# Two-part single-pass reduction of the k squared norms, sharing the q path's upper and lower buffers, with the matching reordering on the engines

A Trainium2 kernel in raw Bass, reviewed for correctness before it was run.

## The reference

~~~python
import numpy as np
import jax
import jax.numpy as jnp
def _softmax(x, axis=-1):
    return jax.nn.softmax(x, axis=axis)
def _gelu(x):
    return jax.nn.gelu(x, approximate=True)
def _silu(x):
    return jax.nn.silu(x)
def _sigmoid(x):
    return jax.nn.sigmoid(x)
def _layernorm(x, axis=-1, eps=1e-05):
    m = jnp.mean(x, axis=axis, keepdims=True)
    v = jnp.var(x, axis=axis, keepdims=True)
    return (x - m) / jnp.sqrt(v + eps)
def _scatter_add(tgt, idx, src, axis=0):
    return tgt.at[idx].add(src)
def _segment_sum(src, seg, n):
    return jax.ops.segment_sum(src, seg, n)
kernel_name = 'mk_seq_preln_d1_jaxref_r8_18ed53'
def setup_inputs(seed: int=0):
    np.random.seed(seed)
    _w = jnp.asarray
    def _L0_attn_setup():
        import jax, jax.numpy as jnp
        import numpy as np
        import math
        D_MODEL = 128
        NUM_HEADS = 16
        key = jax.random.key(seed)
        k1, k2, k3 = jax.random.split(key, 3)
        B, S = (2, 256)
        x = jax.random.normal(k1, (B, S, D_MODEL), dtype=jnp.float32)
        W_kqv = jax.random.normal(k2, (D_MODEL, 3 * D_MODEL), dtype=jnp.float32) * (1.0 / math.sqrt(D_MODEL))
        m = jax.random.normal(k3, (NUM_HEADS, 1, 1), dtype=jnp.float32)
        return {'x': x, 'W_kqv': W_kqv, 'm': m}
    _L0_attn_in = _L0_attn_setup()
    def _L0_ffn_setup():
        import jax, jax.numpy as jnp
        import numpy as np
        DIM = 128
        DEPTH = 6
        HEADS = 16
        DIM_HEAD = 64
        WINDOW = 32
        INNER = HEADS * DIM_HEAD
        DIM_INNER = int(DIM * 4 * 2 / 3)
        QK_SCALE = 8.0
        def shift_tokens(t):
            a, s = jnp.split(t, 2, -1)
            s = jnp.pad(s, ((0, 0), (1, 0), (0, 0)))[:, :-1]
            return jnp.concatenate([a, s], -1)
        def l2norm(t):
            return t / jnp.maximum(jnp.linalg.norm(t, axis=-1, keepdims=True), 1e-12)
        def rotate_half(x):
            x1, x2 = jnp.split(x, 2, -1)
            return jnp.concatenate([-x2, x1], -1)
        def rotary_tables(n):
            half = jnp.arange(0, DIM_HEAD, 2, dtype=jnp.float32)
            inv_freq = 1.0 / 10000.0 ** (half / DIM_HEAD)
            t = jnp.arange(n, dtype=jnp.float32)
            freqs = t[:, None] * inv_freq[None, :]
            freqs = jnp.concatenate([freqs, freqs], -1)
            base_scale = (half + 0.4 * DIM_HEAD) / (1.4 * DIM_HEAD)
            power = (t - n // 2) / (WINDOW // 2)
            scale = base_scale[None, :] ** power[:, None]
            scale = jnp.concatenate([scale, scale], -1)
            return (freqs, scale)
        def local_attention(q, k, v):
            b, h, n, d = q.shape
            w = WINDOW
            nw = n // w
            bq = q.reshape(b, h, nw, w, d)
            bk = k.reshape(b, h, nw, w, d)
            bv = v.reshape(b, h, nw, w, d)
            def look(t):
                p = jnp.pad(t, ((0, 0), (0, 0), (1, 0), (0, 0), (0, 0)))
                return jnp.concatenate([p[:, :, :nw], p[:, :, 1:]], axis=3)
            bk2, bv2 = (look(bk), look(bv))
            seq = jnp.arange(n).reshape(nw, w)
            seq_p = jnp.pad(seq, ((1, 0), (0, 0)), constant_values=-1)
            jt = jnp.concatenate([seq_p[:nw], seq_p[1:]], axis=1)
            it = seq[:, :, None]
            jb = jt[:, None, :]
            mask = (it < jb) | (it > jb + w) | (jb == -1)
            sim = jnp.einsum('bhwie,bhwje->bhwij', bq, bk2) * QK_SCALE
            sim = jnp.where(mask, -jnp.finfo(sim.dtype).max, sim)
            attn = jax.nn.softmax(sim, -1)
            out = jnp.einsum('bhwij,bhwje->bhwie', attn, bv2)
            return out.reshape(b, h, n, d)
        def attn_layer(x, Wqkv, qs, ksc, Wo):
            b, n, _ = x.shape
            qkv = x @ Wqkv
            q, k, v = jnp.split(qkv, 3, -1)
            sh = lambda t: t.reshape(b, n, HEADS, DIM_HEAD).transpose(0, 2, 1, 3)
            q, k, v = (sh(q), sh(k), sh(v))
            q = l2norm(q) * qs
            k = l2norm(k) * ksc
            freqs, scale = rotary_tables(n)
            cos, sin = (jnp.cos(freqs), jnp.sin(freqs))
            q = q * cos * scale + rotate_half(q) * sin * scale
            inv = 1.0 / scale
            k = k * cos * inv + rotate_half(k) * sin * inv
            out = local_attention(q, k, v)
            out = out.transpose(0, 2, 1, 3).reshape(b, n, INNER)
            return out @ Wo
        def ffn_layer(x, g, bln, W1, b1, W2, b2):
            mu = x.mean(-1, keepdims=True)
            var = ((x - mu) ** 2).mean(-1, keepdims=True)
            xn = (x - mu) / jnp.sqrt(var + 1e-05) * g + bln
            hg = xn @ W1 + b1
            a, gate = jnp.split(hg, 2, -1)
            return a * jax.nn.gelu(gate, approximate=False) @ W2 + b2
        key = jax.random.key(seed)
        ks = jax.random.split(key, 8)
        B, N = (2, 256)
        init = lambda k, shape: jax.random.normal(k, shape, jnp.float32) * 0.02
        return {'x': jax.random.normal(ks[0], (B, N, DIM), jnp.float32), 'Wqkv': init(ks[1], (DEPTH, DIM, 3 * INNER)), 'q_scale': jnp.ones((DEPTH, DIM_HEAD), jnp.float32), 'k_scale': jnp.ones((DEPTH, DIM_HEAD), jnp.float32), 'Wo': init(ks[2], (DEPTH, INNER, DIM)), 'ln_g': jnp.ones((DEPTH, DIM), jnp.float32), 'ln_b': jnp.zeros((DEPTH, DIM), jnp.float32), 'W1': init(ks[3], (DEPTH, DIM, 2 * DIM_INNER)), 'b1': jnp.zeros((DEPTH, 2 * DIM_INNER), jnp.float32), 'W2': init(ks[4], (DEPTH, DIM_INNER, DIM)), 'b2': jnp.zeros((DEPTH, DIM), jnp.float32)}
    _L0_ffn_in = _L0_ffn_setup()
    _d = {'L0_attn_x': _L0_attn_in['x'], 'L0_attn_W_kqv': _L0_attn_in['W_kqv'], 'L0_attn_m': _L0_attn_in['m'], 'L0_ffn_Wqkv': _L0_ffn_in['Wqkv'], 'L0_ffn_q_scale': _L0_ffn_in['q_scale'], 'L0_ffn_k_scale': _L0_ffn_in['k_scale'], 'L0_ffn_Wo': _L0_ffn_in['Wo'], 'L0_ffn_ln_g': _L0_ffn_in['ln_g'], 'L0_ffn_ln_b': _L0_ffn_in['ln_b'], 'L0_ffn_W1': _L0_ffn_in['W1'], 'L0_ffn_b1': _L0_ffn_in['b1'], 'L0_ffn_W2': _L0_ffn_in['W2'], 'L0_ffn_b2': _L0_ffn_in['b2']}
    _x0 = _d['L0_attn_x']
    _d['L0_attn_x'] = jax.random.normal(jax.random.fold_in(jax.random.key(seed), 1), (4, 512, 128), dtype=_x0.dtype)
    del _x0
    return _d
def reference(L0_attn_x, L0_attn_W_kqv, L0_attn_m, L0_ffn_Wqkv, L0_ffn_q_scale, L0_ffn_k_scale, L0_ffn_Wo, L0_ffn_ln_g, L0_ffn_ln_b, L0_ffn_W1, L0_ffn_b1, L0_ffn_W2, L0_ffn_b2):
    def _L0_attn_ref(x, W_kqv, m):
        import jax, jax.numpy as jnp
        import numpy as np
        import math
        D_MODEL = 128
        NUM_HEADS = 16
        B, S, D = x.shape
        H = NUM_HEADS
        hd = D // H
        scale = math.sqrt(D)
        kqv = x @ W_kqv
        k, q, v = jnp.split(kqv, 3, axis=-1)
        q = q.reshape(B, S, H, hd)
        k = k.reshape(B, S, H, hd)
        v = v.reshape(B, S, H, hd)
        rel = (jnp.arange(S)[None, :] - jnp.arange(S)[:, None]).astype(x.dtype)
        bias = m[None, :, :, :] * rel[None, None, :, :]
        score = jnp.einsum('bqhd,bkhd->bhqk', q, k) / scale + bias
        causal = jnp.tril(jnp.ones((S, S), dtype=bool))
        score = jnp.where(causal[None, None, :, :], score, -jnp.inf)
        attn = jax.nn.softmax(score, axis=-1)
        out = jnp.einsum('bhqk,bkhd->bqhd', attn, v).reshape(B, S, D)
        return out
    def _L0_ffn_ref(x, Wqkv, q_scale, k_scale, Wo, ln_g, ln_b, W1, b1, W2, b2):
        import jax, jax.numpy as jnp
        import numpy as np
        DIM = 128
        DEPTH = 6
        HEADS = 16
        DIM_HEAD = 64
        WINDOW = 32
        INNER = HEADS * DIM_HEAD
        DIM_INNER = int(DIM * 4 * 2 / 3)
        QK_SCALE = 8.0
        def shift_tokens(t):
            a, s = jnp.split(t, 2, -1)
            s = jnp.pad(s, ((0, 0), (1, 0), (0, 0)))[:, :-1]
            return jnp.concatenate([a, s], -1)
        def l2norm(t):
            return t / jnp.maximum(jnp.linalg.norm(t, axis=-1, keepdims=True), 1e-12)
        def rotate_half(x):
            x1, x2 = jnp.split(x, 2, -1)
            return jnp.concatenate([-x2, x1], -1)
        def rotary_tables(n):
            half = jnp.arange(0, DIM_HEAD, 2, dtype=jnp.float32)
            inv_freq = 1.0 / 10000.0 ** (half / DIM_HEAD)
            t = jnp.arange(n, dtype=jnp.float32)
            freqs = t[:, None] * inv_freq[None, :]
            freqs = jnp.concatenate([freqs, freqs], -1)
            base_scale = (half + 0.4 * DIM_HEAD) / (1.4 * DIM_HEAD)
            power = (t - n // 2) / (WINDOW // 2)
            scale = base_scale[None, :] ** power[:, None]
            scale = jnp.concatenate([scale, scale], -1)
            return (freqs, scale)
        def local_attention(q, k, v):
            b, h, n, d = q.shape
            w = WINDOW
            nw = n // w
            bq = q.reshape(b, h, nw, w, d)
            bk = k.reshape(b, h, nw, w, d)
            bv = v.reshape(b, h, nw, w, d)
            def look(t):
                p = jnp.pad(t, ((0, 0), (0, 0), (1, 0), (0, 0), (0, 0)))
                return jnp.concatenate([p[:, :, :nw], p[:, :, 1:]], axis=3)
            bk2, bv2 = (look(bk), look(bv))
            seq = jnp.arange(n).reshape(nw, w)
            seq_p = jnp.pad(seq, ((1, 0), (0, 0)), constant_values=-1)
            jt = jnp.concatenate([seq_p[:nw], seq_p[1:]], axis=1)
            it = seq[:, :, None]
            jb = jt[:, None, :]
            mask = (it < jb) | (it > jb + w) | (jb == -1)
            sim = jnp.einsum('bhwie,bhwje->bhwij', bq, bk2) * QK_SCALE
            sim = jnp.where(mask, -jnp.finfo(sim.dtype).max, sim)
            attn = jax.nn.softmax(sim, -1)
            out = jnp.einsum('bhwij,bhwje->bhwie', attn, bv2)
            return out.reshape(b, h, n, d)
        def attn_layer(x, Wqkv, qs, ksc, Wo):
            b, n, _ = x.shape
            qkv = x @ Wqkv
            q, k, v = jnp.split(qkv, 3, -1)
            sh = lambda t: t.reshape(b, n, HEADS, DIM_HEAD).transpose(0, 2, 1, 3)
            q, k, v = (sh(q), sh(k), sh(v))
            q = l2norm(q) * qs
            k = l2norm(k) * ksc
            freqs, scale = rotary_tables(n)
            cos, sin = (jnp.cos(freqs), jnp.sin(freqs))
            q = q * cos * scale + rotate_half(q) * sin * scale
            inv = 1.0 / scale
            k = k * cos * inv + rotate_half(k) * sin * inv
            out = local_attention(q, k, v)
            out = out.transpose(0, 2, 1, 3).reshape(b, n, INNER)
            return out @ Wo
        def ffn_layer(x, g, bln, W1, b1, W2, b2):
            mu = x.mean(-1, keepdims=True)
            var = ((x - mu) ** 2).mean(-1, keepdims=True)
            xn = (x - mu) / jnp.sqrt(var + 1e-05) * g + bln
            hg = xn @ W1 + b1
            a, gate = jnp.split(hg, 2, -1)
            return a * jax.nn.gelu(gate, approximate=False) @ W2 + b2
        for i in range(DEPTH):
            x = attn_layer(shift_tokens(x), Wqkv[i], q_scale[i], k_scale[i], Wo[i]) + x
            x = ffn_layer(shift_tokens(x), ln_g[i], ln_b[i], W1[i], b1[i], W2[i], b2[i]) + x
        return x
    x = L0_attn_x
    x = x + _L0_attn_ref(_layernorm(x, axis=-1), L0_attn_W_kqv, L0_attn_m)
    x = x + _L0_ffn_ref(_layernorm(x, axis=-1), L0_ffn_Wqkv, L0_ffn_q_scale, L0_ffn_k_scale, L0_ffn_Wo, L0_ffn_ln_g, L0_ffn_ln_b, L0_ffn_W1, L0_ffn_b1, L0_ffn_W2, L0_ffn_b2)
    return x
_drawn_inputs = setup_inputs
def setup_inputs(seed=0):
    import zlib
    import numpy as np
    out = dict(_drawn_inputs(seed))
    spreads = {'L0_ffn_q_scale': (1.0, 0.6),
     'L0_ffn_k_scale': (1.0, 0.6),
     'L0_ffn_ln_g': (1.0, 0.6),
     'L0_ffn_ln_b': (0.0, 0.8),
     'L0_ffn_b1': (0.0, 0.8),
     'L0_ffn_b2': (0.0, 0.1)}
    factors = {'L0_ffn_W1': 3.916, 'L0_ffn_W2': 3.829}
    for name, (base, spread) in spreads.items():
        noise = np.random.default_rng([zlib.crc32(name.encode()), seed]).standard_normal(out[name].shape)
        drawn = base * np.exp(spread * noise) if base else spread * noise
        out[name] = jnp.asarray(drawn.astype(out[name].dtype))
    for name, factor in factors.items():
        out[name] = (out[name] * factor).astype(out[name].dtype)
    return out
~~~

## The kernel before

This version passed the check below.

Parts that the change does not touch are left out, as marked.

~~~python
from contextlib import ExitStack
import numpy as np
import concourse.bass as bass
from concourse import mybir
F32 = mybir.dt.float32
F32R = mybir.dt.float32r
BF16 = mybir.dt.bfloat16
ALU = mybir.AluOpType
ACT = mybir.ActivationFunctionType
AX_X = mybir.AxisListType.X
P = 128
SEQS, TOK, D = 4, 512, 128
CHUNKS = TOK // P
HEADS = 16
GLOBAL_DIM = D // HEADS
GROUP = 4
SLOT = P // GROUP
MAX_ROW = 3 * GLOBAL_DIM + 4
GROUPS = SEQS * GROUP
STEPS = 2 * CHUNKS
DEPTH = 6
DIM_HEAD = 64
INNER = HEADS * DIM_HEAD
PAIRS = INNER // P
WINDOW = 32
QK_SCALE = 8.0
HALF_P = P // 2
REACH = HALF_P + WINDOW
NEAR = CHUNKS * REACH
TILES = 2 * CHUNKS
GPB = HEADS // GROUP
HALF_HEAD = DIM_HEAD // 2
FFN = int(D * 4 * 2 / 3)
FFN_TILES = [(j * P, min(P, FFN - j * P)) for j in range(-(-FFN // P))]
NF = len(FFN_TILES)
BODIES = DEPTH * SEQS
LN_EPS = 1e-5
MASKED = -1e30
NORM_SHIFT = 20
NORM_CAP = 1e12
LN_EXP = "natural_log_exp_and_others"
V_HALF = CHUNKS
Q_PARTS = 3
V_W = 2
EXTRA = {(2, 0): 79, (2, 1): 1, (3, 0): 1, (3, 1): 1, (4, 0): 1, (4, 1): 1, (5, 0): 1, (5, 1): 1, (6, 0): 1, (6, 1): 1, (7, 0): 1, (7, 1): 1, (8, 0): 1, (8, 1): 1, (9, 0): 1, (9, 1): 1, (10, 0): 1, (10, 1): 1, (11, 0): 1, (11, 1): 1, (12, 0): 1, (12, 1): 1, (13, 0): 1, (13, 1): 1, (14, 0): 1, (14, 1): 1, (15, 0): 1, (15, 1): 1}
def rotary_constants():
    half = np.arange(0, DIM_HEAD, 2, dtype=np.float32)
    inv_freq = (1.0 / np.float32(10000.0) ** (half / DIM_HEAD)).astype(np.float32)
    t = np.arange(TOK, dtype=np.float32)
    freqs = t[:, None] * inv_freq[None, :]
    freqs = np.concatenate([freqs, freqs], -1)
    base = ((half + np.float32(0.4 * DIM_HEAD)) / np.float32(1.4 * DIM_HEAD)).astype(np.float32)
    power = ((t - TOK // 2) / np.float32(WINDOW // 2)).astype(np.float32)
    scale = base[None, :] ** power[:, None]
    scale = np.concatenate([scale, scale], -1).astype(np.float32)
    inv = np.float32(1.0) / scale
    tables = [np.cos(freqs) * scale * np.float32(QK_SCALE), np.sin(freqs) * scale * np.float32(QK_SCALE),
              np.cos(freqs) * inv, np.sin(freqs) * inv]
    return np.stack([np.tile(x[:, 0:HALF_HEAD].T, (GROUP, 1)) for x in tables], 1).astype(np.float32)
def shape_constants():
# ... lines 61 to 65 left out
    near = np.tile(np.where(seen, 0.0, MASKED), (1, CHUNKS))
    first = near.copy()
    first[:, 0:WINDOW] = MASKED
    def by_rows(a):
        return np.tile(a.reshape(2, WINDOW, -1).transpose(1, 0, 2).reshape(WINDOW, -1), (GROUP, 1))
    masks = np.concatenate([by_rows(np.eye(HALF_P)), by_rows(first), by_rows(near), np.eye(P)], 1).astype(np.float32)
    strips = [np.tile(a.reshape(GROUP, SLOT, P).transpose(1, 0, 2).reshape(SLOT, -1), (GROUP, 1))
# ... lines 73 to 95 left out
LOW_Q, LOW_K, SIGN_Q, SIGN_K, M_HI_Q, M_LO_Q, M_HI_K, M_LO_K, C_EPS, C_TINY, C_SHIFT, C_ZERO = range(12)
def build_program(nc, x, w_kqv, m, w_qkv, q_scale, k_scale, w_o, ln_g, ln_b, w_1, b_1, w_2, b_2,
                  rotary, masks, blocks, wide, out):
    with ExitStack() as ctx:
        def sb(name, shape, dt=F32):
            return ctx.enter_context(nc.sbuf_tensor(name, shape, dt))
        def sem(name):
            return ctx.enter_context(nc.semaphore(name))
        ring = [ctx.enter_context(nc.psum_tensor(f"ring{i}", [P, 2, 512], F32)) for i in range(4)]
# ... lines 105 to 228 left out
        a_s2 = sem("g_scores_by_key")
        a_exp = sem("g_exp_ready")
        a_o = sem("g_attended_global")
        a_og = sem("g_group_out")
        a_ot = sem("g_group_turned")
        a_inv = sem("g_sums_inverted")
        a_oe = sem("g_heads_normed")
        a_x1 = sem("g_x_residual")
        a_yt = sem("g_y_turned")
        a_state = sem("g_state_ready")
        s_xin = sem("x_in_loaded")
        s_xs = sem("xs_ready")
        s_xhi = sem("xs_hi_written")
        s_p = [sem("q_proj"), sem("k_proj")]
        s_sq = [sem("q_squared"), sem("k_squared")]
        s_ss = [sem("q_squares_summed_and_parted"), sem("k_squares_summed")]
        s_lt = [sem("q_layer_tables"), sem("k_layer_tables")]
        s_tab = [sem("q_times_tables"), sem("k_times_tables")]
        s_rot = [sem("q_rotated"), sem("k_rotated")]
        s_n2 = [sem("q_norm2"), sem("k_norm2")]
        s_ln = [sem("q_ln"), sem("k_ln")]
        s_r = [sem("q_rnorm"), sem("k_rnorm")]
        s_fin = [sem("q_final"), sem("k_final")]
        s_v = sem("v_proj")
        s_ve = sem("v_out")
        s_s = sem("scores_for_max")
        s_mx = sem("max_ready")
        s_tm = sem("max_turned")
        s_nm = sem("max_row_ready")
        s_st = sem("turned_scores")
        s_e = sem("probs_ready")
# ... lines 260 to 287 left out
        O_BANK, TURN_BANK = bank[6], bank[7]
# ... lines 289 to 296 left out
        RING = ring_order()
        PLACE = {step: at for at, step in enumerate(RING)}
# ... lines 299 to 310 left out
        TURNS = turn_order()
        NORMS = [x for x in TURNS if x[0] in "xy"]
# ... lines 313 to 316 left out
        def _(sp):
# ... lines 318 to 349 left out
            def load_input(g, s, ready=None):
# ... lines 351 to 356 left out
                sp.dma_start(x_in[HALF_P:P, 1:TOK], state[HALF_P:P, s * TOK:(s + 1) * TOK - 1]).then_inc(s_xin, 16)
            def body(g, s, l_rest=None, l_w2=None, l_next=None, first=False, last=False):
                if l_rest is not None:
                    sp.wait_ge(f_x, g - 1)
# ... lines 361 to 397 left out
            load_input(0, 0, 1)
            def layer(l, first=False, last=False):
                body(SEQS * l, 0, l_rest=None if first else l, first=first)
                body(SEQS * l + 1, 1, l_w2=None if first else l, first=first)
# ... lines 402 to 413 left out
        PARAM_LOADS = 1 + 4 * GROUP + 3 + 2 * NF
        CONST_LOADS = 4 + 4
        @block.gpsimd
        def _(pool):
# ... lines 418 to 438 left out
            def sum_squares(n, i):
                pool.wait_ge(s_sq[i], n + 1)
                if not (isinstance(n, int) and n == 0):
                    pool.wait_ge(s_n2[i], n)
                pool.tensor_tensor(sq_sum[:, i, :], sq[:, i, 0, :], sq[:, i, 1, :], ALU.add).then_inc(s_ss[i], 1)
            def rotate(n, i, x):
                pool.wait_ge(s_tab[i], n + 1)
                rot = pool.tensor_tensor(rotated[:, i, x, :], by_cos[:, i, x, :], by_sin[:, i, 1 - x, :], ALU.add)
                if x == 1:
# ... lines 448 to 455 left out
            HALF = D // 2
# ... lines 457 to 465 left out
            def split_w1(l):
# ... lines 467 to 472 left out
                pool.wait_ge(p_w1, l + 1)
                pool.tensor_tensor(w1_lo[:], w1_raw[:], w1_hi[:].bitcast(F32), ALU.subtract).then_inc(s_w1s, 1)
            def body(g, age=2, l_next=None, last=False):
                for grp in range(GPB):
                    n = GPB * g + grp
# ... lines 478 to 503 left out
            rotary(0)
            def layer(l, first=False, last=False):
                body(SEQS * l, age=0 if first else 2)
                body(SEQS * l + 1, age=1 if first else 2)
# ... lines 508 to 516 left out
        def _(pe):
            def three(dst, lhs, rhs, stop=True):
                (lh, ll), (rh, rl) = lhs, rhs
                pe.matmul(dst, lh, rh, start=True, stop=False)
# ... lines 521 to 550 left out
            def project_group(g, k):
# ... lines 552 to 558 left out
                pe.matmul(TURN_BANK[:], (wq_pad, wk_pad)[k][:, grp * P:(grp + 1) * P], xn_t[s % 2][:],
                          start=True, stop=True).then_inc(a_proj, 1)
            def scores_by_query(g, i):
                c, pair = divmod(i, 2)
# ... lines 563 to 691 left out
            def max_banks_free(n, g, grp, age):
                if not (isinstance(n, int) and n == 0):
                    pe.wait_ge(s_lns, n)
                if grp == 1:
# ... lines 696 to 699 left out
                if grp == 2 and age > 1:
                    pe.wait_ge(f_he, NF * g - NF - 1)
            def keys_banks_free(n, g, grp, age, nxt):
                if grp == 0:
                    pe.wait_ge(s_ve, V_HALF * (2 * g + 1) + 1)
                if grp == 1:
                    pe.wait_ge(s_ve, V_HALF * (2 * g + 1) + 3)
                if grp == 2 and age > 1:
                    pe.wait_ge(f_he, NF * g - NF)
                if grp == 3 and nxt:
                    pe.wait_ge(s_ve, V_HALF * (2 * g + 2) + 2)
            def project(n, g, grp, i, parts=(0, 1)):
                if i == 0:
                    pe.wait_ge(s_w, PAIRS * (g // SEQS) + 2 * grp + 2)
                    if grp == 0:
                        pe.wait_ge(s_xs, g + 1)
                for x in parts:
                    mm = three(ring[2 + i][:, x, :], (wqk_hi[:, i, grp, x, :], wqk_lo[:, i, grp, x, :]), (xs_hi, xs_lo))
                if 1 in parts:
                    mm.then_inc(s_p[i], 1)
            def norm2_q(n):
                pe.wait_ge(s_tab[0], n + 1)
                pe.wait_ge(s_ss[0], Q_PARTS * n + 3)
                pe.matmul(bank[4], ones_r[:], ss_hi[:], start=True, stop=False)
                pe.matmul(bank[4], ones_r[:], ss_lo[:], start=False, stop=True).then_inc(s_n2[0], 1)
            def norm2_k(n):
                pe.wait_ge(s_tab[1], n + 1)
                pe.wait_ge(s_ss[1], n + 1)
                pe.matmul(bank[6], head_ones, sq_sum[:, 1, :], start=True, stop=True).then_inc(s_n2[1], 1)
            def value_tile(g, half_, c, b):
                if c == 0:
                    pe.wait_ge(s_w, PAIRS * (g // SEQS) + PAIRS // 2 * (half_ + 1))
                at = slice(half_ * INNER // 2, (half_ + 1) * INNER // 2)
                lhs = (xs_hi[:, c * P:(c + 1) * P], xs_lo[:, c * P:(c + 1) * P])
                three(bank[b], lhs, (wv_hi[:, at], wv_lo[:, at])).then_inc(s_v, 1)
            def upper_half(ap):
                return ap.bitcast(BF16)[:, 1::2]
            def max_scores(n):
                pe.wait_ge(s_fin[0], n + 1)
                pe.wait_ge(s_fin[1], n + 1)
                for b in range(2):
                    for e in range(2):
                        for r in range(GROUP):
                            pe.matmul(max_bank[r][half(e), 0:NEAR], eye_half[head_rows(r), b, :],
                                      (near_first, near_mask)[e][head_rows(r), b, :], start=(b == 0), stop=False)
                for c in range(CHUNKS):
                    for x in range(2):
                        for e in range(2):
                            for r in range(GROUP):
                                at = HALF_P * (2 * c + e)
                                mm = pe.matmul(max_bank[r][half(e), c * REACH:(c + 1) * REACH],
                                               upper_half(q_fin[head_rows(r), x, at:at + HALF_P]),
                                               upper_half(k_fin[head_rows(r), x, at:at + REACH]), start=False,
                                               stop=(c == CHUNKS - 1 and x == 1))
                mm.then_inc(s_s, 1)
            def turn_max(n):
                pe.wait_ge(s_mx, 2 * n + 2)
                for c in range(CHUNKS):
                    mm = pe.matmul(bank[7][:, c * P:(c + 1) * P], neg_max[:, c, :], eye16, start=True, stop=True)
                mm.then_inc(s_tm, 1)
            def turned_scores(n, chunks):
                if chunks[0] == 0:
                    for b in range(2):
                        for e in range(2):
                            for r in range(GROUP):
                                pe.matmul(bank[r][half(e), 0:NEAR], eye_half[head_rows(r), b, :],
                                          near_mask[head_rows(r), b, :], start=(b == 0), stop=False)
                for c in chunks:
                    for x in range(2):
                        for e in range(2):
                            for r in range(GROUP):
                                at = HALF_P * (2 * c + e)
                                pe.matmul(bank[r][half(e), c * REACH:(c + 1) * REACH],
                                          k_fin[head_rows(r), x, WINDOW + at:WINDOW + at + HALF_P],
                                          q_fin[head_rows(r), x, at:at + REACH], start=False, stop=False)
# ... lines 775 to 822 left out
            def mean(f):
                pe.wait_ge(f_sh, f + 1)
                pe.matmul(bank[5], mean_w, x_sh[:], start=True, stop=True).then_inc(f_mean, 1)
            def var(f):
                pe.wait_ge(f_sq, f + 1)
                pe.matmul(bank[5], mean_w, sq_f[:], start=True, stop=True).then_inc(f_var, 1)
            def up(f, i):
                l = f // SEQS
# ... lines 831 to 847 left out
            def body(g, age=2, last=False):
                f, old = g - 1, g - 2
                for grp in range(GPB):
                    n = GPB * g + grp
                    nxt = not (last and grp == GPB - 1)
                    gn, grp_n = (g, grp + 1) if grp + 1 < GPB else (g + 1, 0)
                    max_banks_free(n, g, grp, age)
                    max_scores(n)
                    if nxt:
                        q_bank_free(n + 1, g, grp, age)
                        project(n + 1, gn, grp_n, 0)
# ... lines 859 to 863 left out
                    if grp == 2 and age > 1:
                        up(old, 5)
                    if grp == 3 and nxt:
                        value_tile(g + 1, 0, 1, 6)
                    turn_max(n)
                    if not (isinstance(n, int) and n == 0):
                        pe.wait_ge(s_nrm, n)
                    turned_scores(n, (0, 1))
                    if nxt:
                        keys_banks_free(n, g, grp, age, nxt)
                        project(n + 1, gn, grp_n, 1, parts=(0,))
                        pe.wait_ge(s_nm, n + 1)
                        project(n + 1, gn, grp_n, 1, parts=(1,))
                    turned_scores(n, (2, 3))
                    take_maxima(n)
                    if nxt:
                        pe.wait_ge(s_tab[0], n + 2)
                    if grp == 0 and age > 1:
                        up(old, 0)
                    if grp == 1 and age > 0:
                        mean(f)
                    if grp == 2 and age > 0:
                        var(f)
                    if grp == 3 and nxt:
                        value_tile(g + 1, 0, 2, 5)
                    if nxt:
                        norm2_q(n + 1)
                    attend(n, g, grp, 0)
                    if grp == 0 and age > 1:
                        up(old, 1)
                    if nxt:
                        norm2_k(n + 1)
                    if grp == 0 and age > 0:
                        out_proj(f, 1, 0)
                    if grp == 1 and age > 1:
                        up(old, 3)
                    attend(n, g, grp, 1)
                    if grp == 0:
                        if age > 1:
                            pe.wait_ge(s_ln[0], n + 2)
                            up(old, 2)
                        if age > 0:
                            out_proj(f, 1, 1)
                    if grp == 1 and age > 1:
                        up(old, 4)
                    if grp == 2 and age > 1:
                        pe.wait_ge(f_ln, g)
                        down(old, range(NF))
                    if grp == 3 and nxt:
                        pe.wait_ge(s_ln[0], n + 2)
                        value_tile(g + 1, 0, 3, 4)
                    attend(n, g, grp, 2)
                    if grp == 0:
# ... lines 917 to 926 left out
                    if grp == 3:
                        if nxt:
                            pe.wait_ge(s_ve, V_HALF * (2 * g + 2) + 3)
                        else:
# ... lines 931 to 935 left out
            norm2_q(0)
            norm2_k(0)
            pe.wait_ge(s_tab[0], 1)
            pe.wait_ge(s_ln[0], 1)
            for c, b in enumerate((5, 4, 0, 1)):
# ... lines 941 to 983 left out
        def _(act):
# ... lines 985 to 990 left out
            def turned_x_out(s):
                act.wait_ge(a_xt, s + 1)
                act.activation(xn_t[s % 2][:], TURN_BANK[:], ACT.Copy).then_inc(a_xte, 1)
            def state_out(s):
                act.wait_ge(a_yt, s + 1)
                act.activation(state[:, s * TOK:(s + 1) * TOK], TURN_BANK[:], ACT.Copy).then_inc(a_state, 1)
            def values_out(s):
                act.wait_ge(a_v, s + 1)
# ... lines 999 to 1019 left out
            def group_out(g):
                act.wait_ge(a_o, CHUNKS * (g + 1))
                if g > 0:
                    act.wait_ge(a_ot, g)
                act.activation(o_group[:], O_BANK[:], ACT.Copy).then_inc(a_og, 1)
            act.preload_act_table_set(LN_EXP)
            act.wait_ge(s_const, 16 * CONST_LOADS)
# ... lines 1027 to 1054 left out
                if grp == 0 and s + 1 < SEQS:
                    rstd_of("x", s + 1)
                if grp == 1 and s > 0:
                    rstd_of("y", s - 1)
            state_out(SEQS - 1)
            def layer_tables(l, i):
                if not (isinstance(l, int) and l == 0):
                    act.wait_ge(s_tab[i], GPB * SEQS * l)
                for part, x, factor in ((0, 0, 0), (0, 1, 1), (1, 0, 0), (1, 1, 2)):
                    one = act.activation(tabs[:, i, part, x, :], rot_sb[:, 2 * i + part, :], ACT.Identity,
                                         scale=scales[:, i, factor, bass.ds(l, 1)])
                one.then_inc(s_lt[i], 1)
            def square(n, i):
                act.wait_ge(s_p[i], n + 1)
                if not (isinstance(n, int) and n == 0):
                    act.wait_ge(s_ss[i], Q_PARTS * n if i == 0 else n)
                act.activation(sq[:, i, :, :], ring[2 + i][:], ACT.Square).then_inc(s_sq[i], 1)
            def upper_part(n):
                act.wait_ge(s_ss[0], Q_PARTS * n + 1)
                act.activation(ss_hi[:], sq_sum[:, 0, :], ACT.Copy).then_inc(s_ss[0], 1)
            def rnorm(n, i):
                act.wait_ge(s_n2[i], n + 1)
                if not (isinstance(n, int) and n == 0):
                    act.wait_ge(s_fin[i], n)
                act.activation(r_norm[:, i, :], bank[4 + 2 * i], ACT.Ln, bias=const(C_TINY),
                               scale=float(2 ** NORM_SHIFT)).then_inc(s_ln[i], 1)
                act.wait_ge(s_ln[i], n + 1)
                act.activation(r_norm[:, i, :], r_norm[:, i, :], ACT.Exp, bias=const(C_SHIFT), scale=-0.5
                               ).then_inc(s_r[i], 1)
            def value_out(g, half_, c, b):
                if c == 0 and half_ == 1 and not (isinstance(g, int) and g == 0):
                    act.wait_ge(s_o, GPB * g)
                if c == 0 and half_ == 0 and not (isinstance(g, int) and g == 0):
                    act.wait_ge(s_o, GPB * g - GPB // 2)
                act.wait_ge(s_v, V_HALF * (2 * g + half_) + c + 1)
                act.activation(v_sb[:, c, half_ * INNER // 2:(half_ + 1) * INNER // 2], bank[b], ACT.Copy
                               ).then_inc(s_ve, 1)
            def max_row(n):
                act.wait_ge(s_tm, n + 1)
                if not (isinstance(n, int) and n == 0):
                    act.wait_ge(s_st, n)
                act.activation(neg_row[:, 0:TOK], bank[7], ACT.Copy).then_inc(s_nm, 1)
            def exps(n):
                act.wait_ge(s_st, n + 1)
                if not (isinstance(n, int) and n == 0):
                    act.wait_ge(s_o, n)
                for pair in range(2):
                    act.activation(probs_t[:, 2 * pair:2 * pair + 2, :], ring[pair][:, :, 0:NEAR], ACT.Exp
                                   ).then_inc(s_e, 1)
            def invert_sums(n):
                act.wait_ge(s_sums, n + 1)
                if not (isinstance(n, int) and n == 0):
                    act.wait_ge(s_nrm, n)
                act.activation(inv_sums[:], bank[2], ACT.Ln).then_inc(s_lns, 1)
                act.wait_ge(s_lns, n + 1)
                act.activation(inv_sums[:], inv_sums[:], ACT.Exp, scale=-1.0).then_inc(s_sum, 1)
# ... lines 1111 to 1113 left out
            def rstd_ffn(f):
                act.wait_ge(f_var, f + 1)
                act.activation(rstd_f, bank[5], ACT.Ln, bias=const(C_EPS)).then_inc(f_ln, 1)
                act.wait_ge(f_ln, f + 1)
                act.activation(rstd_f, rstd_f, ACT.Exp, scale=-0.5).then_inc(f_rstd, 1)
            def gelus(f):
                l = f // SEQS
                act.preload_act_table(ACT.Gelu)
                for i, b in ((0, 5), (1, 3), (2, 4)):
                    n = FFN_TILES[i][1]
                    act.wait_ge(f_h, 2 * NF * f + i + 1)
                    act.activation(gates[0:n, i, :], bank[b][0:n, :], ACT.Gelu, bias=b1_sb[0:n, i, bass.ds(l, 1)]
                                   ).then_inc(f_gelu, 1)
            def body(g, age=2, l_next=None, last=False):
                f, old = g - 1, g - 2
                for grp in range(GPB):
                    n = GPB * g + grp
                    nxt = not (last and grp == GPB - 1)
                    if nxt:
                        square(n + 1, 0)
                    if grp == 0:
                        value_out(g, 1, 0, 6)
                    if grp == 1:
                        value_out(g, 1, 2, 6)
                    if grp == 3 and nxt:
                        value_out(g + 1, 0, 1, 6)
                    max_row(n)
                    if nxt:
                        upper_part(n + 1)
                        square(n + 1, 1)
                    exps(n)
                    if nxt:
                        rnorm(n + 1, 0)
                    if grp == 2 and age > 0:
                        rstd_ffn(f)
                    if grp == 3 and nxt:
                        value_out(g + 1, 0, 2, 5)
                    if nxt:
                        rnorm(n + 1, 1)
                    invert_sums(n)
                    if grp == 0 and age > 1:
                        gelus(old)
                    if grp == 0:
                        value_out(g, 1, 1, 5)
                        if age > 1:
                            act.preload_act_table_set(LN_EXP)
                    if grp == 1 and age > 0:
                        square_f(f)
                    if grp == 1:
                        value_out(g, 1, 3, 4)
                    if grp == 2 and l_next is not None:
                        layer_tables(l_next, 0)
                    if grp == 2 and not last:
                        value_out(g + 1, 0, 0, 4)
                    if grp == 2 and l_next is not None:
                        layer_tables(l_next, 1)
                    if grp == 3 and nxt:
                        value_out(g + 1, 0, 3, 4)
            act.wait_ge(v0, 23)
            for i in range(2):
                layer_tables(0, i)
            for i in range(2):
                square(0, i)
            upper_part(0)
            for i in range(2):
                rnorm(0, i)
            for c, b in enumerate((5, 4, 0, 1)):
                value_out(0, 0, c, b)
            def layer(l, first=False, last=False):
                body(SEQS * l, age=0 if first else 2)
                body(SEQS * l + 1, age=1 if first else 2)
                body(SEQS * l + 2)
                body(SEQS * l + SEQS - 1, l_next=None if last else l + 1, last=last)
            layer(0, first=True)
            with act.Fori(1, DEPTH - 1) as l:
                layer(l)
            layer(DEPTH - 1, last=True)
            gelus(BODIES - 2)
            act.preload_act_table_set(LN_EXP)
# ... lines 1193 to 1196 left out
        def _(dve):
# ... lines 1198 to 1205 left out
            dve.tensor_copy(blocks_sb[:].rearrange("p a b c -> p (a b c)"), blocks_raw)
            dve.tensor_copy(ones_r[:], head_ones)
            dve.tensor_copy(mask_sb[:], mask_raw).then_inc(v0, 1)
            n = GLOBAL_DIM
# ... lines 1210 to 1214 left out
            dve.wait_ge(v0, 12)
            dve.tensor_tensor(m_lo, m_col[:], m_round[:].bitcast(F32), ALU.subtract).then_inc(v0, 1)
            dve.wait_ge(v0, 13)
            for slots in v_slots[0] + v_slots[1]:
# ... lines 1219 to 1260 left out
            def query_max(g, i):
# ... lines 1262 to 1264 left out
                dve.tensor_reduce(row_max[:, g % 2, c, at:at + SLOT + 1:SLOT], ring_pair(1, g, i)[:, :, 0:(c + 1) * P],
                                  AX_X, ALU.max, negate=True).then_inc(a_max, 1)
            def max_into_rows(g):
                dve.wait_ge(a_tn, g + 1)
# ... lines 1269 to 1316 left out
            HALF = D // 2
            dve.memset(x_in[HALF:P, 0:1], 0.0).then_inc(v0, 1)
            dve.memset(x_sh[HALF:P, 0:1], 0.0).then_inc(v0, 1)
            dve.memset(q_fin[:, :, TOK:], 0.0).then_inc(v0, 1)
            dve.memset(k_fin[:, :, 0:WINDOW], 0.0).then_inc(v0, 1)
            dve.tensor_scalar(scales[:, :, 2, :], scales[:, :, 1, :], -1.0, None, ALU.mult).then_inc(v0, 1)
            dve.wait_ge(v0, 23)
            dve.memset(scratch[:, 0:1], 0.0).then_inc(f_x, 1)
            def times_tables(n, l, i):
                dve.wait_ge(s_sq[i], n + 1)
                if l is not None:
                    dve.wait_ge(s_lt[i], l + 1)
                if not (isinstance(n, int) and n == 0):
                    dve.wait_ge(s_rot[i], n)
                    dve.wait_ge(s_fin[i], n)
                dve.tensor_tensor(by_cos[:, i, :, :], ring[2 + i][:], tabs[:, i, 0, :, :], ALU.mult)
                dve.tensor_tensor(by_sin[:, i, :, :], ring[2 + i][:], tabs[:, i, 1, :, :], ALU.mult).then_inc(s_tab[i], 1)
            def lower_part(n):
                dve.wait_ge(s_ss[0], Q_PARTS * n + 2)
                dve.tensor_tensor(ss_lo[:], sq_sum[:, 0, :], ss_hi[:].bitcast(F32), ALU.subtract).then_inc(s_ss[0], 1)
            def final(n, i):
                dve.wait_ge(s_r[i], n + 1)
                dve.wait_ge(s_rot[i], n + 1)
                if not (isinstance(n, int) and n == 0):
                    dve.wait_ge(s_st, n)
                dst = (q_fin[:, :, 0:TOK], k_fin[:, :, WINDOW:])[i]
                dve.scalar_tensor_tensor(out=dst, in0=r_norm[:, i, :].unsqueeze(1).to_broadcast([P, 2, TOK]),
                                         scalar=NORM_CAP, in1=rotated[:, i, :, :],
                                         op0=ALU.min, op1=ALU.mult).then_inc(s_fin[i], 1)
            def maxima(n):
                if not (isinstance(n, int) and n == 0):
                    dve.wait_ge(s_tm, n)
                dve.wait_ge(s_s, n + 1)
                for pair in range(2):
                    at = 2 * pair * SLOT
                    dve.tensor_reduce(neg_max[:, :, at:at + SLOT + 1:SLOT].rearrange("p c h -> p h c"),
                                      max_ring[pair][:, :, 0:NEAR].rearrange("p h (c k) -> p h c k", c=CHUNKS),
                                      AX_X, ALU.max, negate=True).then_inc(s_mx, 1)
            def shifted_input(g):
                dve.wait_ge(s_xin, 32 * (g + 1))
                dve.tensor_copy(xs_hi, x_in[:]).then_inc(s_xhi, 1)
                dve.wait_ge(s_xhi, g + 1)
                dve.tensor_tensor(xs_lo, x_in[:], xs_hi.bitcast(F32), ALU.subtract).then_inc(s_xs, 1)
            def normalise_out(n, grp):
                dve.wait_ge(s_sum, n + 1)
# ... lines 1362 to 1364 left out
            def first_half(g):
                at = (g % SEQS) * TOK
                dve.wait_ge(f_wa, g + 1)
                dve.tensor_tensor(state[:, bass.ds(at, TOK)], bank[5], state[:, bass.ds(at, TOK)], ALU.add
                                  ).then_inc(f_part, 1)
            def mid(f):
                at = (f % SEQS) * TOK
                dve.wait_ge(f_wb, f + 1)
                dve.wait_ge(f_part, f + 1)
                dve.tensor_tensor(state[:, bass.ds(at, TOK)], bank[7], state[:, bass.ds(at, TOK)], ALU.add
                                  ).then_inc(f_mid, 1)
            def centre(f):
                dve.wait_ge(f_mean, f + 1)
                dve.tensor_tensor(x_cen[:], x_sh[:], bank[5], ALU.subtract).then_inc(f_cen, 1)
            def norm_ffn(f):
                l = f // SEQS
# ... lines 1381 to 1387 left out
                dve.scalar_tensor_tensor(out=y_lo, in0=y_f[:], scalar=shift, in1=y_hi.bitcast(F32),
                                         op0=ALU.add, op1=ALU.subtract).then_inc(f_ylo, 1)
            def value(f, j):
                l = f // SEQS
                n = FFN_TILES[j][1]
                dve.wait_ge(f_h, 2 * NF * f + NF + j + 1)
                dve.wait_ge(f_gelu, NF * (f + 1))
                dve.scalar_tensor_tensor(out=gates[0:n, j, :], in0=bank[(7, 3, 6)[j]][0:n, :],
                                         scalar=b1_sb[0:n, NF + j, bass.ds(l, 1)], in1=gates[0:n, j, :],
                                         op0=ALU.add, op1=ALU.mult).then_inc(f_he, 1)
            def residual(f):
# ... lines 1399 to 1401 left out
                dve.wait_ge(f_mid, f + 1)
                dve.scalar_tensor_tensor(out=state[:, bass.ds(at, TOK)], in0=bank[5],
                                         scalar=vecs[:, 2, bass.ds(l, 1)], in1=state[:, bass.ds(at, TOK)],
                                         op0=ALU.add, op1=ALU.add).then_inc(f_x, 1)
            def body(g, age=2, last=False):
                f, old = g - 1, g - 2
                for grp in range(GPB):
                    n = GPB * g + grp
                    nxt = not (last and grp == GPB - 1)
                    l = None if grp + 1 < GPB else (g + 1) // SEQS
                    maxima(n)
                    if grp == 2 and age > 1:
                        value(old, 2)
                    if nxt:
                        times_tables(n + 1, l, 0)
                        lower_part(n + 1)
                        times_tables(n + 1, l, 1)
                    if grp == 2 and not last:
                        dve.wait_ge(s_p[1], GPB * (g + 1))
                        dve.wait_ge(s_v, V_HALF * (2 * g + 2))
                        shifted_input(g + 1)
                    if grp == 1 and age > 0:
                        centre(f)
                    if nxt:
                        final(n + 1, 0)
                    if grp == 1 and age > 1:
                        value(old, 0)
                    if grp == 3 and age > 0:
                        norm_ffn(f)
                    if nxt:
                        final(n + 1, 1)
                    if grp == 0 and age > 0:
                        mid(f)
                    if grp == 1 and age > 1:
                        value(old, 1)
                    if grp == 2 and age > 1:
                        residual(old)
                    normalise_out(n, grp)
                    if grp == 3:
                        first_half(g)
            shifted_input(0)
            times_tables(0, 0, 0)
            lower_part(0)
            times_tables(0, 0, 1)
            for i in range(2):
                final(0, i)
            body(0, age=0)
            body(1, age=1)
            with dve.Fori(2, BODIES - 1) as g:
                body(g)
            body(BODIES - 1, last=True)
            f = BODIES - 1
            mid(f)
            centre(f)
            for j in range(NF):
                value(f - 1, j)
            residual(f - 1)
            norm_ffn(f)
            for j in range(NF):
                value(f, j)
            residual(f)
            for i in range(SEQS * CHUNKS):
                dve.wait_ge(o_t, i // 4 + 1)
                dve.tensor_tensor(x_tok[:, i, :], x_tok[:, i, :], bank[(i // 4) % 2][:, (i % 4) * P:(i % 4 + 1) * P],
                                  ALU.add).then_inc(o_e, 1)
_INS = ['L0_attn_x', 'L0_attn_W_kqv', 'L0_attn_m', 'L0_ffn_Wqkv', 'L0_ffn_q_scale', 'L0_ffn_k_scale', 'L0_ffn_Wo',
        'L0_ffn_ln_g', 'L0_ffn_ln_b', 'L0_ffn_W1', 'L0_ffn_b1', 'L0_ffn_W2', 'L0_ffn_b2']
def kernel(**inputs):
    import concourse.bacc as bacc
    from concourse.bass_utils import run_bass_kernel_spmd
    nc = bacc.Bacc("TRN2", target_bir_lowering=False, num_devices=1)
    arrays, args = {}, []
    masks, blocks, wide = shape_constants()
    host = [(name, np.ascontiguousarray(inputs[name])) for name in _INS]
    host += [("rotary", rotary_constants()), ("masks", masks), ("blocks", blocks), ("wide", wide)]
    for name, a in host:
        arrays[f"in_{name}"] = a
        args.append(nc.dram_tensor(f"in_{name}", a.shape, mybir.dt.from_np(a.dtype), kind="ExternalInput").ap())
    out = nc.dram_tensor("out_0", (SEQS, TOK, D), F32, kind="ExternalOutput").ap()
# ... lines 1481 to 1484 left out
~~~

## The change

The k head norms were summed over partitions by one fp32 matmul of `sq_sum[:, 1, :]` with `head_ones`. This version treats k as q is already treated: ScalarE writes an upper part in `ss_hi`, VectorE writes the remainder in `ss_lo`, and TensorE adds two matmuls against `ones_r` in `bank[6]`. The q and k paths take turns on the same two buffers, under new waits on `s_n2`. `norm2_k` is issued later in the groups where its inputs arrive later, and `EXTRA` is retuned from 79 to 77.

~~~diff
--- before.py
+++ after.py
@@ -39,11 +39,11 @@
 NORM_SHIFT = 20
 NORM_CAP = 1e12
 LN_EXP = "natural_log_exp_and_others"
 V_HALF = CHUNKS
-Q_PARTS = 3
+PARTS = 3
 V_W = 2
-EXTRA = {(2, 0): 79, (2, 1): 1, (3, 0): 1, (3, 1): 1, (4, 0): 1, (4, 1): 1, (5, 0): 1, (5, 1): 1, (6, 0): 1, (6, 1): 1, (7, 0): 1, (7, 1): 1, (8, 0): 1, (8, 1): 1, (9, 0): 1, (9, 1): 1, (10, 0): 1, (10, 1): 1, (11, 0): 1, (11, 1): 1, (12, 0): 1, (12, 1): 1, (13, 0): 1, (13, 1): 1, (14, 0): 1, (14, 1): 1, (15, 0): 1, (15, 1): 1}
+EXTRA = {(2, 0): 77, (2, 1): 1, (3, 0): 1, (3, 1): 1, (4, 0): 1, (4, 1): 1, (5, 0): 1, (5, 1): 1, (6, 0): 1, (6, 1): 1, (7, 0): 1, (7, 1): 1, (8, 0): 1, (8, 1): 1, (9, 0): 1, (9, 1): 1, (10, 0): 1, (10, 1): 1, (11, 0): 1, (11, 1): 1, (12, 0): 1, (12, 1): 1, (13, 0): 1, (13, 1): 1, (14, 0): 1, (14, 1): 1, (15, 0): 1, (15, 1): 1}
 def rotary_constants():
     half = np.arange(0, DIM_HEAD, 2, dtype=np.float32)
     inv_freq = (1.0 / np.float32(10000.0) ** (half / DIM_HEAD)).astype(np.float32)
     t = np.arange(TOK, dtype=np.float32)
@@ -240,9 +240,9 @@
         s_xs = sem("xs_ready")
         s_xhi = sem("xs_hi_written")
         s_p = [sem("q_proj"), sem("k_proj")]
         s_sq = [sem("q_squared"), sem("k_squared")]
-        s_ss = [sem("q_squares_summed_and_parted"), sem("k_squares_summed")]
+        s_ss = [sem("q_squares_summed_and_parted"), sem("k_squares_summed_and_parted")]
         s_lt = [sem("q_layer_tables"), sem("k_layer_tables")]
         s_tab = [sem("q_times_tables"), sem("k_times_tables")]
         s_rot = [sem("q_rotated"), sem("k_rotated")]
         s_n2 = [sem("q_norm2"), sem("k_norm2")]
@@ -718,15 +718,16 @@
                 if 1 in parts:
                     mm.then_inc(s_p[i], 1)
             def norm2_q(n):
                 pe.wait_ge(s_tab[0], n + 1)
-                pe.wait_ge(s_ss[0], Q_PARTS * n + 3)
+                pe.wait_ge(s_ss[0], PARTS * n + 3)
                 pe.matmul(bank[4], ones_r[:], ss_hi[:], start=True, stop=False)
                 pe.matmul(bank[4], ones_r[:], ss_lo[:], start=False, stop=True).then_inc(s_n2[0], 1)
             def norm2_k(n):
                 pe.wait_ge(s_tab[1], n + 1)
-                pe.wait_ge(s_ss[1], n + 1)
-                pe.matmul(bank[6], head_ones, sq_sum[:, 1, :], start=True, stop=True).then_inc(s_n2[1], 1)
+                pe.wait_ge(s_ss[1], PARTS * n + 3)
+                pe.matmul(bank[6], ones_r[:], ss_hi[:], start=True, stop=False)
+                pe.matmul(bank[6], ones_r[:], ss_lo[:], start=False, stop=True).then_inc(s_n2[1], 1)
             def value_tile(g, half_, c, b):
                 if c == 0:
                     pe.wait_ge(s_w, PAIRS * (g // SEQS) + PAIRS // 2 * (half_ + 1))
                 at = slice(half_ * INNER // 2, (half_ + 1) * INNER // 2)
@@ -890,15 +891,20 @@
                         norm2_q(n + 1)
                     attend(n, g, grp, 0)
                     if grp == 0 and age > 1:
                         up(old, 1)
-                    if nxt:
+                    if grp == 0 and nxt:
                         norm2_k(n + 1)
                     if grp == 0 and age > 0:
                         out_proj(f, 1, 0)
                     if grp == 1 and age > 1:
+                        pe.wait_ge(s_tab[1], n + 2)
                         up(old, 3)
+                    if grp == 1 and nxt:
+                        norm2_k(n + 1)
                     attend(n, g, grp, 1)
+                    if grp > 1 and nxt:
+                        norm2_k(n + 1)
                     if grp == 0:
                         if age > 1:
                             pe.wait_ge(s_ln[0], n + 2)
                             up(old, 2)
@@ -1066,13 +1072,17 @@
                 one.then_inc(s_lt[i], 1)
             def square(n, i):
                 act.wait_ge(s_p[i], n + 1)
                 if not (isinstance(n, int) and n == 0):
-                    act.wait_ge(s_ss[i], Q_PARTS * n if i == 0 else n)
+                    act.wait_ge(s_ss[i], PARTS * n)
                 act.activation(sq[:, i, :, :], ring[2 + i][:], ACT.Square).then_inc(s_sq[i], 1)
-            def upper_part(n):
-                act.wait_ge(s_ss[0], Q_PARTS * n + 1)
-                act.activation(ss_hi[:], sq_sum[:, 0, :], ACT.Copy).then_inc(s_ss[0], 1)
+            def upper_part(n, i):
+                act.wait_ge(s_ss[i], PARTS * n + 1)
+                if i == 1:
+                    act.wait_ge(s_n2[0], n + 1)
+                elif not (isinstance(n, int) and n == 0):
+                    act.wait_ge(s_n2[1], n)
+                act.activation(ss_hi[:], sq_sum[:, i, :], ACT.Copy).then_inc(s_ss[i], 1)
             def rnorm(n, i):
                 act.wait_ge(s_n2[i], n + 1)
                 if not (isinstance(n, int) and n == 0):
                     act.wait_ge(s_fin[i], n)
@@ -1138,12 +1148,13 @@
                     if grp == 3 and nxt:
                         value_out(g + 1, 0, 1, 6)
                     max_row(n)
                     if nxt:
-                        upper_part(n + 1)
+                        upper_part(n + 1, 0)
                         square(n + 1, 1)
                     exps(n)
                     if nxt:
+                        upper_part(n + 1, 1)
                         rnorm(n + 1, 0)
                     if grp == 2 and age > 0:
                         rstd_ffn(f)
                     if grp == 3 and nxt:
@@ -1173,9 +1184,10 @@
             for i in range(2):
                 layer_tables(0, i)
             for i in range(2):
                 square(0, i)
-            upper_part(0)
+            for i in range(2):
+                upper_part(0, i)
             for i in range(2):
                 rnorm(0, i)
             for c, b in enumerate((5, 4, 0, 1)):
                 value_out(0, 0, c, b)
@@ -1330,11 +1342,11 @@
                     dve.wait_ge(s_rot[i], n)
                     dve.wait_ge(s_fin[i], n)
                 dve.tensor_tensor(by_cos[:, i, :, :], ring[2 + i][:], tabs[:, i, 0, :, :], ALU.mult)
                 dve.tensor_tensor(by_sin[:, i, :, :], ring[2 + i][:], tabs[:, i, 1, :, :], ALU.mult).then_inc(s_tab[i], 1)
-            def lower_part(n):
-                dve.wait_ge(s_ss[0], Q_PARTS * n + 2)
-                dve.tensor_tensor(ss_lo[:], sq_sum[:, 0, :], ss_hi[:].bitcast(F32), ALU.subtract).then_inc(s_ss[0], 1)
+            def lower_part(n, i):
+                dve.wait_ge(s_ss[i], PARTS * n + 2)
+                dve.tensor_tensor(ss_lo[:], sq_sum[:, i, :], ss_hi[:].bitcast(F32), ALU.subtract).then_inc(s_ss[i], 1)
             def final(n, i):
                 dve.wait_ge(s_r[i], n + 1)
                 dve.wait_ge(s_rot[i], n + 1)
                 if not (isinstance(n, int) and n == 0):
@@ -1413,10 +1425,11 @@
                     if grp == 2 and age > 1:
                         value(old, 2)
                     if nxt:
                         times_tables(n + 1, l, 0)
-                        lower_part(n + 1)
+                        lower_part(n + 1, 0)
                         times_tables(n + 1, l, 1)
+                        lower_part(n + 1, 1)
                     if grp == 2 and not last:
                         dve.wait_ge(s_p[1], GPB * (g + 1))
                         dve.wait_ge(s_v, V_HALF * (2 * g + 2))
                         shifted_input(g + 1)
@@ -1440,10 +1453,11 @@
                     if grp == 3:
                         first_half(g)
             shifted_input(0)
             times_tables(0, 0, 0)
-            lower_part(0)
+            lower_part(0, 0)
             times_tables(0, 0, 1)
+            lower_part(0, 1)
             for i in range(2):
                 final(0, i)
             body(0, age=0)
             body(1, age=1)
~~~

## The check

The check is the build for the chip, then a run in the instruction-level simulator with its race detector on. The run must end, and the outputs must be finite and agree with the reference within bounds. The ways it can end:

A. it passes
B. a data race: two accesses to the same memory (SBUF, PSUM or DRAM) that nothing orders, a PSUM bank conflict among them
C. a semaphore race: a wait that different increments can meet, or an increment or clear that is not ordered with a wait and can change what the wait sees
D. deadlock or hang: instructions wait on each other for ever, whether the build finds the cycle, the simulator stops, or the run times out
E. NaN or inf turns up in an output or on the way
F. wrong values: finite, but they differ from the reference by more than the check allows
G. a read of memory that was never written or still holds another tile's data, or an access out of bounds
H. the build refuses the kernel: no space, an operand or instruction that the hardware rules do not allow, or a check of the builder such as low-precision accumulation
I. the chip stops the program with an error

## The review, before the run

**Shared `ss_hi` and `ss_lo` (largest risk).** ScalarE writes `ss_hi`; VectorE and TensorE read it. VectorE writes `ss_lo`; TensorE reads it.
- q(n) to k(n): `upper_part(n, 1)` has `act.wait_ge(s_n2[0], n + 1)`. That increment sits on the second q matmul, which follows `pe.wait_ge(s_ss[0], PARTS * n + 3)`. Both TensorE reads and VectorE's read of `ss_hi` are therefore over.
- k(n-1) to q(n): `act.wait_ge(s_n2[1], n)` closes it the same way.
- `lower_part(n, i)` waits for `PARTS * n + 2`, which ScalarE gives only after those waits, so `ss_lo` is covered transitively.
- At n = 0, q has no earlier reader and k waits for `s_n2[0] >= 1`.

**`s_ss[1]` counts.** Per n, Pool brings 3n+1, ScalarE 3n+2 and VectorE 3n+3.
- Pool's next increment waits for `s_n2[1] >= n+1`, which TensorE gives after seeing 3n+3. The three incrementers never overlap.
- `square(n, 1)` waits for 3n, so Pool has finished reading `sq[:, 1]`.
- The same Pool wait protects `sq_sum[:, 1, :]` from ScalarE's and VectorE's new reads. All visible users were converted, and the maximum of 288 equals that of `s_ss[0]`.

**Deadlock, prologue.** ScalarE runs both squares, then `upper_part(0, 0)`. VectorE runs `lower_part(0, 0)`, and TensorE's `norm2_q(0)` releases `upper_part(0, 1)`. `lower_part(0, 1)` and `norm2_k(0)` follow.

**Deadlock, steady state.** VectorE now stops in `lower_part(n + 1, 1)` until ScalarE has passed `exps(n)` and TensorE has finished `norm2_q(n + 1)`.
- `exps(n)` needs `s_st`, issued before `norm2_q`. The k projection's `f_he` in group 2 comes from `value(old, 2)`, ahead of the stop.
- Before `norm2_q` TensorE runs `up(old, 0)`, `mean(f)`, `var(f)` or a value tile. Their visible inputs come from earlier groups: `mid(f)` in group 0, and `centre(f)` with `square_f(f)` in group 1.
- `centre`, `shifted_input`, `final` and `norm_ffn` now come after the stop. No visible step needed to pass it waits for them in the same group.
- ScalarE's `rnorm(n + 1, 0)` and `rstd_ffn(f)` now sit behind Pool's `sum_squares(n + 1, 1)`. A cycle would close, for example, if Pool waited for the same group's `f_rstd` or `f_cen` before that sum. Pool's group body is left out, so this place deserves the least trust; nothing shown puts such a wait there.

**Banks 6 and 7.**
- `up(old, 3)` writes bank 7 and now precedes `norm2_k`, which used to supply the `s_tab[1]` wait. The new `pe.wait_ge(s_tab[1], n + 2)` replaces it. `times_tables` itself waits for `s_sq[1]`, so ScalarE's square has left bank 7 too.
- In group 0 `norm2_k` stays ahead of `out_proj(f, 1, 0)`, so the bank 7 guard is kept there.
- In groups 2 and 3 `norm2_k` moves behind `attend(n, g, grp, 1)`. `norm2_k` carries its own `s_tab[1]` wait, and no visible step between writes bank 6 or 7.
- Later reuse of bank 6 follows the `s_fin[1]` wait in `max_scores`, hence `rnorm`'s read.
- The two accumulating matmuls are adjacent, with `start=True` then `start=False`. The PSUM page of the Trainium skill has the first clear the bits in that bank and the second add, which holds here.

**Operands and numerics.** `ones_r` is a copy of `head_ones`. The shapes and operand types are those of the accepted q path, and upper plus lower keeps the accuracy q already has. `ACT.Copy` adds no table of its own on that path.

**Trip coverage.** `norm2_k(n + 1)` is issued exactly once per group: group 0, group 1, or `grp > 1`. `nxt` is false only in the last group of the last body, on every engine. ScalarE and VectorE add their k parts under the same `nxt`.

**`EXTRA`.** Its use is left out. One entry drops by two, with no visible counter tied to it.

Chances: A 86%, B 3%, C 2%, D 5%, E 0.5%, F 1.5%, G 0.5%, H 1%, I 0.5%.

Forecast: A

## The result

The version passed the check.

## An earlier try

An earlier version of this change failed with a data race:

~~~text
PsumBankConflict: PSUM bank conflict (core 0): Activation READ(ring1) and the earlier PE WRITE(ring1) both use PSUM bank 3, partitions 0-31, and nothing orders them: the earlier instruction is PE instruction #5683 and engine Activation is only synchronized with PE instructions through #5677. Two engines may not access one 2048-byte PSUM bank within the same 32-partition quadrant at the same time, reads included and whether or not their bytes overlap (here partitions 0-127 on PE and 0-127 on Activation): the bank is one single-ported RAM per partition and the hardware does not arbitrate. On trn2 the NEFF runs to completion and NRT reports TRAINIUM_NC_ERROR_TYPE_PSUM_COLLISION (NRT_EXEC_COMPLETED_WITH_ERR, code 1004), a colliding read can return corrupted data and a colliding Activation or DVE write is mostly dropped; measured for every pairing of a PE write, an Activation read or write and a DVE read or write in one block, clean across quadrants and across banks. Order the two with a semaphore wait, or put them on different banks. (neuron-cc's scheduler fences such pairs, in a pass concourse does not run; Tile serializes the accesses to each PSUM bank.)
[cut]
~~~

From that version to this one:

~~~diff
--- before.py
+++ after.py
@@ -883,27 +883,28 @@
                         up(old, 0)
                     if grp == 1 and age > 0:
                         mean(f)
                     if grp == 2 and age > 0:
                         var(f)
                     if grp == 3 and nxt:
                         value_tile(g + 1, 0, 2, 5)
                     if nxt:
                         norm2_q(n + 1)
+                    attend(n, g, grp, 0)
                     if grp == 0 and age > 1:
                         up(old, 1)
-                    if grp == 1 and age > 1:
-                        up(old, 3)
-                    attend(n, g, grp, 0)
                     if grp == 0 and nxt:
                         norm2_k(n + 1)
                     if grp == 0 and age > 0:
                         out_proj(f, 1, 0)
+                    if grp == 1 and age > 1:
+                        pe.wait_ge(s_tab[1], n + 2)
+                        up(old, 3)
                     if grp == 1 and nxt:
                         norm2_k(n + 1)
                     attend(n, g, grp, 1)
                     if grp > 1 and nxt:
                         norm2_k(n + 1)
                     if grp == 0:
                         if age > 1:
                             pe.wait_ge(s_ln[0], n + 2)
                             up(old, 2)
~~~

## Why

The version is case A. The risky places are the two shared buffers, the counts on `s_ss`, and the order of TensorE work around the PSUM banks. The earlier try bears on the last.

**`ss_hi` and `ss_lo`.** Each buffer serves q(n), then k(n), then q(n+1).
- ScalarE may write k's upper part only after `act.wait_ge(s_n2[0], n + 1)`. That increment sits on the second q matmul, so TensorE's reads are done. `norm2_q` itself waited for `PARTS * n + 3`, so VectorE's read in `lower_part(n, 0)` is done too.
- `act.wait_ge(s_n2[1], n)` does the same from k(n-1) to q(n).
- `ss_lo` has no wait of its own against TensorE. `lower_part` waits for `PARTS * n + 2`, which ScalarE gives only after the waits above.
- Dropping the `s_n2[0]` wait would let k's upper part land while TensorE still reads q's. Not run.

**Counts.** For each n, `s_ss[1]` goes to 3n+1 by Pool, 3n+2 by ScalarE and 3n+3 by VectorE, each increment waiting for the one before. Pool starts the next three only after `s_n2[1]` reaches n+1. Leaving `n + 1` in `norm2_k` would have let its `s_ss[1]` wait pass at n = 0 on Pool's sum alone, before k's parts existed. Not run.

**Bank 3, the earlier try.** That version issued `up(old, 1)` straight after `norm2_q(n + 1)`, ahead of `attend(n, g, grp, 0)`.
- The banks in `gelus`, `((0, 5), (1, 3), (2, 4))`, put gate tile 1 in bank 3, the second half of `ring1`.
- In the code shown, ScalarE reads bank 3 in two places. One is the gelu of that tile, which waits for `f_h`. The other is the second pass of `exps(n)`, which reads `ring[1][:, :, 0:NEAR]`.
- So `up(old, 1)` could write bank 3 while, or before, `exps(n)` read the scores there. This matches "Activation READ(ring1) and the earlier PE WRITE(ring1) both use PSUM bank 3".
- The present version puts `attend(n, g, grp, 0)` back in front, the order of the version that passed. The body of `attend` is left out; a wait on `s_e` there is the likely guard, but that is an inference.

**Bank 7.** `up(old, 3)` writes the bank that `value(old, 0)` reads, bank 7, which also holds half of the k projection in `ring[3]`. Formerly `norm2_k` preceded it and carried the `s_tab[1]` wait. Now `pe.wait_ge(s_tab[1], n + 2)` stands in front of it. VectorE's `times_tables` has then finished with the bank, and so has ScalarE's square, since `times_tables` waits for `s_sq[1]`. The earlier try lacked this line, but its report names bank 3. Whether bank 7 would also have been reported is not settled.

**Progress.** VectorE's new stop in `lower_part(n + 1, 1)` needs `norm2_q(n + 1)` on TensorE and Pool's k sum. The `up(old, 0)`, `mean(f)`, `var(f)` or value tile that TensorE issues just before `norm2_q` rests, as far as shown, on steps of earlier groups; `var(f)` in group 2, for example, needs `centre(f)` of group 1. What TensorE visibly needs there from VectorE in the same group, such as `maxima(n)`, stands ahead of the stop. Pool's body is left out, so only the passing run shows that it closes no cycle.

**Not settled.** The printed diff between the two versions moves `up(old, 1)` and `up(old, 3)` together, so the runs do not separate the two moves; the bank number in the report does. How much margin the result had, and what the change does to run time, is not shown.

## On a chip

The pass leaves open how the two-part k sum rounds on the chip and whether the new order gains time; nothing shown measures either. The bank ordering matters there: by the Trainium skill's page "PSUM — Partial Sum Buffer", the hardware does not arbitrate a collision, and the run completes with status 1004, possibly with wrong data.

## The review in hindsight

The forecast was right. The deciding step was to follow each reuse of `ss_hi` to a wait on `s_n2`, and then to see that "The new `pe.wait_ge(s_tab[1], n + 2)` replaces it" for the guard that `norm2_k` used to give `up(old, 3)`.

The review also named Pool's left-out body as the place to trust least. The run closes that doubt; the lines shown do not.

One gap is small but real. The bank section covers banks 6 and 7 only. Bank 3, where the earlier try collided, is not mentioned, nor is the place of `up(old, 1)` after `attend(n, g, grp, 0)`. That place is the same as in the version that passed, so the conclusion needed no more than a line saying so. The line was worth writing, because the change reorders calls in the same stretch of the body, though not those of group 0.

## What to carry to other kernels

When calls are reordered on one engine, list for each moved call the PSUM banks it reads or writes and the other engines that read or write those banks. Then find the wait that orders them, because it may sit inside a neighbouring call that no longer comes first. If a call that carried such a wait moves later, repeat the wait in front of the call that relied on it. When two paths begin to share a buffer, check the hand-over in both directions, including the one into the next trip.
